# A change to a kernel

A Trainium2 kernel in raw Bass. Each change is traced through the code before it is run; then its result is given, and at the end why.

## The inputs

From the reference program:

~~~python
kernel_name = 'mk_sandwich_d1_jaxref_r8_345f2d'
~~~

The reference program's inputs, by name, type and shape:

~~~text
L0_attn_x: float32 [4, 256, 256]
L0_attn_norm_w: float32 [256]
L0_attn_in_proj_w: float32 [1024, 256]
L0_attn_conv_w: float32 [512, 1, 4]
L0_attn_conv_b: float32 [512]
L0_attn_x_proj_w: float32 [33, 512]
L0_attn_dt_w: float32 [512, 1]
L0_attn_dt_b: float32 [512]
L0_attn_A_log: float32 [512, 16]
L0_attn_D_param: float32 [512]
L0_attn_out_proj_w: float32 [256, 512]
L0_ffn_router_weight: float32 [32, 256]
L0_ffn_e_bias: float32 [32]
L0_ffn_Wg: float32 [32, 176, 256]
L0_ffn_Wu: float32 [32, 176, 256]
L0_ffn_Wd: float32 [32, 256, 176]
L0_ffn_sWg: float32 [352, 256]
L0_ffn_sWu: float32 [352, 256]
L0_ffn_sWd: float32 [256, 352]
~~~

## The kernel

This version passes the check below. Parts that the changes do not touch are left out, as marked.

~~~python
import math
from contextlib import ExitStack
import concourse.bass as bass
import numpy as np
from concourse import mybir
ALU = mybir.AluOpType
ACT = mybir.ActivationFunctionType
AX = mybir.AxisListType
F32 = mybir.dt.float32
F32R = mybir.dt.float32r
BF16 = mybir.dt.bfloat16
F16 = mybir.dt.float16
I32 = mybir.dt.int32
P = 128
BATCH, SEQ, D = 4, 256, 256
TOK = BATCH * SEQ
NT = TOK // P
HALF = 512
NH = TOK // HALF
TPH = NT // NH
KD = D // P
DI = 512
NQ = DI // P
NS = 16
KC = 4
NX = 2 * NS + 1
EPS = 1e-5
E, I, SI = 32, 176, 352
NG, TKG, TOPK = 8, 4, 8
GE = E // NG
SCALE = 2.5
NBS = (SI + P - 1) // P
WB = 2 * KD * P + D
RING = 3
assert NBS == RING
LEAD = NH * NBS
HI = I // 2
GU = 2 * I
WE = KD * GU + 2 * D
HR = P // 2
HALVES = (TOK * TOPK + E * (HR - 1)) // HR
TILES = (HALVES + 1) // 2
SLOTS = TILES
# ... lines 44 to 50 stand in the diff
BOUNDED = "DVE takes the minimum with the last expert, and a sum of zeros and ones is not negative"
TILE_WORK = XG * ROW + 2 * KD * P + 4 * I + 4 * P + YB * D + 4 * SLOTS + YB
NOWHERE = 2.0 ** 20
# ... lines 54 to 65 stand in the diff
OFF_CB = OFF_CONV + NQ * KC
OFF_XP = OFF_CB + NQ
# ... lines 68 to 70 left out
OFF_DP = OFF_AL + NQ * NS
OFF_RW = OFF_DP + NQ
# ... lines 73 to 79 stand in the diff
            return ctx.enter_context(nc.sbuf_tensor(name, shape, dt))
        def sem(name):
            return ctx.enter_context(nc.semaphore(name))
        x_sb = sb("x_sb", [P, NT, D])
        x1 = sb("x1", [P, NT, D])
        par = sb("par", [P, NPAR])
        idn = sb("idn", [P, P])
        eb = sb("eb", [P, E])
        stats = sb("stats", [P, NT, 6])
        mv = sb("mv", [P, NT, 2])
# ... lines 90 to 98 stand in the diff
            def sbe(name, shape, dt=F32):
                return early.enter_context(nc.sbuf_tensor(name, shape, dt))
# ... lines 101 to 133 left out
        with ExitStack() as routing:
            def sbr(name, shape, dt=F32):
                return routing.enter_context(nc.sbuf_tensor(name, shape, dt))
# ... lines 137 to 139 left out
            xn2 = sbr("xn2", [P, NT, D])
            xfh = sbr("xfh", [P, KD, TOK], F32R)
            xfl = sbr("xfl", [P, KD, TOK], F32R)
            rwh = sbr("rwh", [P, KD, E], F32R)
            rwl = sbr("rwl", [P, KD, E], F32R)
            wh = sbr("wh", [P, RING, WB], F32R)
            wl = sbr("wl", [P, RING, WB], F32R)
            sg = sbr("sg", [P, 2, HALF])
# ... lines 148 to 161 stand in the diff
            ct = sbr("ct", [P, 8, E])
            pos8 = sbr("pos8", [P, NT * TOPK])
            hi8 = sbr("hi8", [P, NT * TOPK], F16)
            lo8 = sbr("lo8", [P, NT * TOPK], F16)
            ones = sbr("ones", [P, NT * E])
        sfc = rt[:, 9, :]
        scores = rt[:, 10, :]
# ... lines 169 to 185 left out
        ps = ctx.enter_context(nc.psum_tensor("ps", [P, 8, HALF], F32))
        def pair(k):
            return ps[:, 2 * k:2 * k + 2, :].rearrange("p a b -> p (a b)")
        rows_d = nc.dram_tensor("token_rows", [TOK, ROW], F32, kind="Internal").ap()
        y_d = nc.dram_tensor("expert_rows", [YROWS, D], F32, kind="Internal").ap()
        b_scratch = nc.dram_tensor("b_scratch", [NS, TOK], F32, kind="Internal").ap()
# ... lines 192 to 200 left out
        dve_step = sem("dve_step")
# ... lines 202 to 234 left out
        s_cb = sem("c_broadcast_done")
        s_hc = sem("hc_ready")
# ... lines 237 to 243 stand in the diff
        s_var3 = sem("variance3_ready")
        s_xf = sem("xf_ready")
        s_tp2 = sem("xf_transposed")
        s_lg = sem("logits_done")
        s_sc = sem("scores_ready")
        s_cmb = sem("combine_ready")
        s_rwh = sem("router_weights_high_ready")
        s_rwl = sem("router_weights_low_ready")
        s_scT = sem("scores_transposed")
        s_xh = sem("xf_high_ready")
        s_xl = sem("xf_low_ready")
        s_g = sem("gate_done")
        s_u = sem("up_done")
        s_d = sem("down_done")
        s_sg = sem("silu_gate_ready")
        s_h = sem("h_ready")
        s_hh = sem("h_high_ready")
        s_hl = sem("h_low_ready")
# ... lines 262 to 269 stand in the diff
        s_dest = sem("destinations_ready")
        s_crow = sem("token_weights_stored")
        s_mask = sem("chosen_experts_ready")
        s_rank = sem("ranks_ready")
        s_oh = sem("one_hots_ready")
        s_ohi = sem("tile_one_hots_ready")
        s_hit = sem("token_one_hots_ready")
        s_ohm = sem("one_hots_summed")
# ... lines 278 to 283 left out
        s_rows = sem("token_rows_stored")
# ... lines 285 to 308 left out
        def _(sp):
# ... lines 310 to 336 left out
            sp.dma_start(csum[:], sums_d).then_inc(s_con, 16)
            sp.wait_ge(s_dbu, NS * NQ - 1)
            sp.wait_ge(s_scan, NS * NQ - 1)
            for b in range(RING):
                sp.dma_start(wraw[:, b, :], w_shared[b]).then_inc(s_wld[b], 16)
            def load_expert(e):
                sp.dma_start(wexp[:, e * WE:(e + 1) * WE], w_exp[e]).then_inc(s_wx[e // GROUP_E], 16)
            for e in range(EARLY_E):
                load_expert(e)
            sp.wait_ge(s_yz, NQ + 1)
            sp.wait_ge(s_o, NT)
# ... lines 348 to 363 stand in the diff
            sp.wait_ge(s_dn, TILES)
            yt = y_d.rearrange("(p t k) d -> p t k d", p=P, t=NT)
            for t in range(NT):
                sp.dma_start(yall[:, t, :, :], yt[:, t, :, :]).then_inc(s_fl[t], 16)
            ot = out.rearrange("b s d -> (b s) d").rearrange("(t p) d -> p t d", p=P)
            for c in range(NT // 2):
                sp.wait_ge(s_fin, 2 * c + 2)
                sp.dma_start(ot[:, 2 * c:2 * c + 2, :], x1[:, 2 * c:2 * c + 2, :]).then_inc(s_out, 16)
            sp.wait_ge(s_out, 16 * (NT // 2))
        @block.tensor
        def _(pe):
            def keep_warm(n, bank, moving, cols):
                for _ in range(n):
                    mm = nc.tensor.matmul(ps[:, bank, 0:cols], idn[:], moving, start=True, stop=True)
                return mm
# ... lines 379 to 450 left out
            for q in range(NQ):
                for k in range(4):
# ... lines 453 to 456 left out
                    if k == 1 and q:
                        pe.wait_ge(s_yz, q)
# ... lines 459 to 464 left out
                with pe.Fori(1, 4) as j:
                    for k in range(4):
                        c_bcast(4 * j + k, (s_hc, 4 * j + (NS * q + k)))
# ... lines 468 to 518 stand in the diff
                    mm = nc.tensor.transpose(ps[:, ROUTER_BANK, t * E:(t + 1) * E], scoresT[:, t * P:(t + 1) * P],
                                             idn[0:E, 0:E])
                mm.then_inc(s_scT, 1)
            def ranks():
                pe.wait_ge(s_mask, 1)
                pe.wait_ge(s_mz, 1)
                pe.wait_ge(s_scc, 1)
                pe.wait_ge(s_con, 32)
                nc.tensor.matmul(ps[:, ROUTER_BANK, 0:(NT + 1) * E], csum[:, 0, :], mask[:], start=True, stop=False,
                                 skip_group_check=True)
                for t in range(NT):
                    rest = mask[:, t * E:(t + 1) * E].rearrange("p (a e) -> p a e", a=1).to_broadcast([P, NT - t, E])
                    mm = nc.tensor.matmul(ps[:, ROUTER_BANK, (t + 1) * E:(NT + 1) * E].rearrange("p (a e) -> p a e", e=E),
                                          csum[:, 1, :], rest, start=False, stop=(t == NT - 1), skip_group_check=True)
                mm.then_inc(s_rank, 1)
# ... lines 534 to 541 stand in the diff
                        mm = nc.tensor.matmul(ps[:, ROUTER_BANK, first:first + SLOTS], lo[:, k, :], hi[:, k, :],
# ... lines 543 to 614 stand in the diff
                pe.wait_ge(s_gat[j % XG], 16 * (j // XG + 1))
# ... lines 616 to 642 left out
            def tile_down(j, at):
# ... lines 644 to 646 left out
                for k in range(2):
                    for h in range(2):
                        mm = nc.tensor.matmul(ps[h * HR:(h + 1) * HR, YBB[j % 2], 0:D],
                                              hT[0:HI, j % 2, k * P + h * HR:k * P + (h + 1) * HR],
                                              second[0:HI, j % WBUF, KD * GU + k * D:KD * GU + (k + 1) * D] if h else
                                              wexp[0:HI, bass.ds(at + (KD * GU + k * D), D)], start=(k == 0),
# ... lines 653 to 659 stand in the diff
                if j % 8 == 0:
# ... lines 661 to 683 left out
        def _(act):
# ... lines 685 to 775 left out
            def w_high(slot, wait_load, wait_down):
                act.wait_ge(s_wld[slot], wait_load)
# ... lines 778 to 791 stand in the diff
                    act.wait_ge(s_h, step - 1)
                nc.scalar.activation(sg[:, par2, :], ps[:, GATE_BANK[par2], :], ACT.Silu).then_inc(s_sg, 1)
            def h_high(par2, step, first=False):
                act.wait_ge(s_h, step + 1)
                if not first:
                    act.wait_ge(s_d, step - 1)
                nc.scalar.copy(hh[:, par2, :], hbuf[:, par2, :]).then_inc(s_hh, 1)
            act.wait_ge(s_scan, NS * NQ)
# ... lines 800 to 856 stand in the diff
                if j >= 2:
                    act.wait_ge(s_gu, j - 1)
                nc.scalar.copy(xt[:, j % 2, :], ps[:, XTB[j % 2], 0:KD * P]).then_inc(s_xt, 1)
# ... lines 860 to 864 left out
            def copy_weights(j, at):
# ... lines 866 to 869 left out
                nc.scalar.copy(second[:, j % WBUF, :], wexp[:, bass.ds(at, WE)]).then_inc(s_sec, 1)
            def second_experts(j):
                _, ats = nc.values_load_multi_w_load_instructions(tw[0:1, SLOTS + j:SLOTS + j + 8], engines=[act.engine],
# ... lines 873 to 883 stand in the diff
                    copy_weights(j + 1, ats[(j + 1) % 8])
# ... lines 885 to 887 left out
            def expert_norm(t):
                act.wait_ge(s_nmr, t + 1)
                nc.scalar.activation(x1[:, t, :], x1[:, t, :], ACT.Identity, scale=rstd[:, t:t + 1],
                                     bias=nmr[:, t:t + 1]).then_inc(s_nrm, 1)
            for t in range(NT):
                act.wait_ge(s_var4, t + 1)
                nc.scalar.activation(sd[:, t:t + 1], mv[:, t, 1:2], ACT.Sqrt).then_inc(s_sd4, 1)
# ... lines 895 to 898 left out
        def _(pool):
# ... lines 900 to 997 left out
            def two_ranks(t):
                pool.wait_ge(s_fl[t], 16)
# ... lines 1000 to 1005 stand in the diff
                if t >= 2:
# ... lines 1007 to 1010 left out
        def _(dve):
            count = [0]
            def after(ins):
# ... lines 1014 to 1036 stand in the diff
                for t in range(g * TPH, (g + 1) * TPH):
                    last = nc.vector.bn_stats(stats[:, t, :], x_sb[:, t, :])
                after(last)
                for t in range(g * TPH, (g + 1) * TPH):
                    last = nc.vector.bn_aggr(mv[:, t, :], stats[:, t, :])
                after(last)
                after(nc.vector.tensor_scalar(dv[:, ts, 0], mv[:, ts, 1], EPS, None, ALU.add))
                nc.vector.scalar_tensor_tensor(out=dv[:, ts, 1], in0=dv[:, ts, 0], scalar=EPS, in1=mv[:, ts, 1],
                                               op0=ALU.mult, op1=ALU.add).then_inc(s_var, 1)
# ... lines 1046 to 1145 left out
            for h in range(NH):
                cols = slice(h * HALF, (h + 1) * HALF)
                dve.wait_ge(s_scan, NS * NQ)
                dve.wait_ge(s_cb, NS * NQ)
                nc.vector.tensor_tensor(hs[:, 3, cols], hs[:, 3, cols], ps[:, 4 + h, :], ALU.mult).then_inc(s_hc, 1)
            def gate_last(h):
                cols = slice(h * HALF, (h + 1) * HALF)
                dve.wait_ge(s_y, NS * NQ + h)
# ... lines 1154 to 1215 stand in the diff
                return a.rearrange("p (t g e) -> p t g e", t=NT, g=NG)
            dve.wait_ge(s_wout, 32)
            dve.wait_ge(s_scT, 1)
# ... lines 1219 to 1221 left out
            def v(slot, part):
                return rt[:, slot, part * W:(part + 1) * W].rearrange("p (t g) -> p t g", t=NT)
            def pairs(part):
                return rt[:, 1, 2 * part * W:2 * (part + 1) * W].rearrange("p (t g e) -> p t g e", t=NT, g=NG)
            even, odd = r4(sfc)[:, :, :, 0:GE:2], r4(sfc)[:, :, :, 1:GE:2]
            nc.vector.tensor_tensor(pairs(0), even, odd, ALU.max)
            after(nc.vector.tensor_tensor(pairs(1), even, odd, ALU.min))
            nc.vector.tensor_tensor(v(2, 0), pairs(0)[:, :, :, 0], pairs(0)[:, :, :, 1], ALU.max)
            nc.vector.tensor_tensor(v(2, 1), pairs(0)[:, :, :, 0], pairs(0)[:, :, :, 1], ALU.min)
# ... lines 1231 to 1236 stand in the diff
            after(nc.vector.memset(rt[:, 5, 0:NT * NG].rearrange("p (t g) -> p t g", t=NT)[:, :, TKG:NG], NO_SCORE))
# ... lines 1238 to 1244 stand in the diff
            after(nc.vector.tensor_tensor(r4(rt[:, 4, :]), r4(sfc), gm, ALU.mult))
# ... lines 1246 to 1252 stand in the diff
                                               in_to_replace=rt[:, 5, t * TOPK:(t + 1) * TOPK],
                                               in_values=rt[:, 4, t * E:(t + 1) * E], imm_value=MARK)
# ... lines 1255 to 1260 stand in the diff
                                                 op0=ALU.is_equal, op1=ALU.mult))
            after(nc.vector.tensor_reduce(rt[:, 5, 0:NT], r3(rt[:, 7, :]), AX.X, ALU.add))
# ... lines 1263 to 1265 left out
            nc.vector.scalar_tensor_tensor(out=cwd[:, :, 0:E], in0=r3(rt[:, 7, :]), scalar=SCALE, in1=inv,
                                           op0=ALU.mult, op1=ALU.mult).then_inc(s_cmb, 1)
# ... lines 1268 to 1274 stand in the diff
            dve.wait_ge(s_rank, 1)
            after(nc.vector.tensor_scalar(tiles, count_ps, HR / 2 - 0.5, 1.0 / HR, ALU.add, ALU.mult))
# ... lines 1277 to 1293 left out
            def one_hot(dst, first, n, values):
                src = iotas[:, first * TOPK:(first + n) * TOPK].rearrange("p (s k) -> p s k", k=TOPK)
                val = values.rearrange("p (a k) -> p a k", a=1).to_broadcast([P, n, TOPK])
# ... lines 1297 to 1307 stand in the diff
            after(last)
            nc.vector.tensor_reduce(ct[0:SLOTS, 7, 0:2], ct[0:SLOTS, 5:7, :], AX.X, ALU.add).then_inc(s_tec, 1)
            slot_ps = ps[:, ROUTER_BANK, (NT + 1) * E:(NT + 1) * E + SLOTS]
            expert_ps = ps[0:1, UP_BANK[0], 0:2 * SLOTS].rearrange("a (h j) -> a h j", h=2)
            dve.wait_ge(s_ohm, NT)
            nc.vector.tensor_scalar(gidx[:], slot_ps, 1.0, 1.0, ALU.max, ALU.subtract).then_inc(s_idx, 1)
            nc.vector.tensor_scalar(zpad[:], slot_ps, 0.0, NOWHERE, ALU.is_equal, ALU.mult).then_inc(s_pad, 1)
            dve.wait_ge(s_tem, 1)
            nc.vector.tensor_scalar(te[:].rearrange("a (j h) -> a h j", h=2), expert_ps, E - 1.0, None, ALU.min)
            nc.vector.tensor_scalar(tw[:].rearrange("a (h j) -> a h j", h=2), expert_ps, E - 1.0, float(WE), ALU.min,
                                    ALU.mult).then_inc(s_te, 1)
            GUB, THB, YBB = (0, 1), (4, 5), (7, 6)
# ... lines 1320 to 1386 left out
def kernel(**inputs):
# ... lines 1388 to 1394 left out
    params = np.concatenate([
        rows(a("attn_norm_w"), KD).reshape(P, -1),
        rows(a("attn_conv_w").reshape(DI, KC), NQ).reshape(P, -1),
        rows(a("attn_conv_b"), NQ).reshape(P, -1),
        rows(a("attn_x_proj_w").T, NQ).reshape(P, -1),
        rows(a("attn_dt_w"), NQ).reshape(P, -1),
# ... lines 1401 to 1404 left out
    ], axis=1)
# ... lines 1406 to 1412 left out
    gate_up = np.concatenate([a("ffn_Wg"), a("ffn_Wu")], axis=1).transpose(0, 2, 1)
    down = np.zeros((E, P, 2, D), np.float32)
    down[:, :HI] = a("ffn_Wd").transpose(0, 2, 1).reshape(E, 2, HI, D).transpose(0, 2, 1, 3)
    w_exp = np.concatenate([gate_up.reshape(E, KD, P, GU).transpose(0, 2, 1, 3).reshape(E, P, KD * GU),
# ... lines 1417 to 1423 stand in the diff
    sel_row = np.zeros((NX, P), np.float32)
# ... lines 1425 to 1448 left out
~~~

## The check

Each version is built for the chip and then run in the instruction-level simulator with its race detector on. The run must end, and the outputs must be finite and agree with the reference within bounds. A version can fail by a data race, a semaphore race, a deadlock, NaN or inf, wrong values, a read of memory that it has not written, or a refusal by the build. The simulator fills memory that was never written with NaN and refuses most reads of bytes that still belong to an earlier tile.

## Change 1, to the kernel above

~~~diff
--- before.py
+++ after.py
@@ -44,7 +44,7 @@
 AHEAD = 4
 assert TILES % AHEAD == 0
 ROW = D + 2 * E
-EARLY_E, SECOND_E, THIRD_E = 13, 20, 28
+EARLY_E, SECOND_E = 13, 20
 GROUP_E = 4
 XG, YB, WBUF = 4, 4, 4
 BIG = 1.5 * 2 ** 23
@@ -54,12 +54,15 @@
 YROWS = TOK * TOPK
 GATE_BANK, UP_BANK = (4, 7), (5, 6)
 ROUTER_BANK = UP_BANK[1]
-LOGIT_BANK = (ROUTER_BANK, 1)
+LOGIT_BANK = (1, 3)
 IN_ORDER = (0, 1, 2, 4, 3, 5, 6, 7)
 IN_SLOT = (2, 3, 0, 2, 1, 0, 3, 2)
 QUARTER = TOK // 4
 WARM_START, WARM_BETWEEN, WARM_IN_PROJ, WARM_SOFTPLUS, WARM_SCAN = 6, 8, 4, 5, 5
-WARM_INDEX, WARM_STEP, WARM_TILES = 8, 2, 12
+WARM_TILES = 8
+OHB = 3
+PAIR = 2
+NPAIR = NT // PAIR
 MARK, NO_SCORE = -3.0e38, 3.0e38
 OFF_NW = 0
 OFF_CONV = OFF_NW + KD
@@ -73,7 +76,8 @@
 OFF_TOK = OFF_RW + KD * E
 OFF_LANE64 = OFF_TOK + NT
 OFF_IOTA = OFF_LANE64 + 1
-NPAR = OFF_IOTA + 2
+OFF_EPS = OFF_IOTA + 2
+NPAR = OFF_EPS + 1
 def build(nc, x, w_in, params, w_out, e_bias, w_shared, w_exp, ident_d, sel_row_d, sel_c_d, sums_d, iotas_d, out):
     with ExitStack() as ctx:
         def sb(name, shape, dt=F32):
@@ -90,9 +94,12 @@
         sd = sb("sd", [P, NT])
         rstd = sb("rstd", [P, NT])
         nmr = sb("nmr", [P, NT])
+        nm1 = sb("nm1", [P, NT])
+        nm2 = sb("nm2", [P, NT])
         dv = sb("dv", [P, NT, 2])
         sdv = sb("sdv", [P, NT, 2])
         rdv = sb("rdv", [P, NT, 2])
+        mv2, sd2, rstd2 = dv, sdv[:, :, 0], sdv[:, :, 1]
         a_sb = sb("a_sb", [P, NQ * NS])
         csum = sb("csum", [P, 2, P], BF16)
         with ExitStack() as early:
@@ -148,14 +155,13 @@
             hbuf = sbr("hbuf", [P, 2, HALF])
             hh = sbr("hh", [P, 2, HALF], F32R)
             hl = sbr("hl", [P, 2, HALF], F32R)
-            sumsT = sbr("sumsT", [P, KD, TOK])
-            used = EARLY_E * WE + 3 * RING * WB + TOK + NT * D + 2 * KD * TOK + 2 * KD * E + 8 * HALF + KD * TOK
+            used = EARLY_E * WE + 3 * RING * WB + TOK + NT * D + 2 * KD * TOK + 2 * KD * E + 8 * HALF
             sbr("late_experts", [P, E * WE - used])
             iotas = sbr("iotas", [P, (P + SLOTS) * TOPK], F16)
-            lo1 = sbr("lo1", [P, 2, P * TOPK], F16)
-            hi1 = sbr("hi1", [P, 2, SLOTS * TOPK], F16)
-            hit = sbr("hit", [P, 2, SLOTS * TOPK], F16)
-            sbr("tile_work", [P, TILE_WORK - (P + SLOTS) * TOPK // 2 - (P + 2 * SLOTS) * TOPK])
+            lo1 = sbr("lo1", [P, OHB, P * TOPK], F16)
+            hi1 = sbr("hi1", [P, OHB, SLOTS * TOPK], F16)
+            hit = sbr("hit", [P, OHB, SLOTS * TOPK], F16)
+            sbr("tile_work", [P, TILE_WORK - ((P + SLOTS) + OHB * (P + 2 * SLOTS)) * TOPK // 2])
             rt = sbr("rt", [P, 11, NT * E])
             cwd = sbr("cwd", [P, NT, 2 * E])
             mask = sbr("mask", [P, (NT + 1) * E], BF16)
@@ -237,7 +243,6 @@
         s_y = sem("y_added")
         s_yz = sem("yz_ready")
         s_o = sem("out_proj_done")
-        s_r = sem("last_residual_sum_ready")
         s_sd2 = sem("deviation2_ready")
         s_sd3 = sem("deviation3_ready")
         s_var2 = sem("variance2_ready")
@@ -262,8 +267,9 @@
         s_wld = [sem(f"expert_weights_loaded{k}") for k in range(RING)]
         s_wh = sem("w_high_ready")
         s_wl = sem("w_low_ready")
-        s_acc = sem("sums_copied")
-        s_tp3 = sem("sums_transposed")
+        s_nm = sem("norm2_scales_ready")
+        s_m1 = sem("norm1_shift_ready")
+        s_x2 = sem("x2_shifted")
         s_ysh = sem("shared_sums_ready")
         s_scc = sem("scores_copied")
         s_mz = sem("mask_padding_zeroed")
@@ -348,16 +354,18 @@
             sp.dma_start(iotas[:], iotas_d).then_inc(s_con, 16)
             sp.wait_ge(s_wl, NBS)
             load_expert(EARLY_E)
+            rows_t = rows_d.rearrange("(t p) c -> p t c", p=P)
+            for g in range(NH):
+                ts = slice(g * TPH, (g + 1) * TPH)
+                sp.wait_ge(s_xf, TPH * (g + 1))
+                sp.dma_start(rows_t[:, ts, 0:D], xn2[:, ts, :]).then_inc(s_rows, 16)
             sp.wait_ge(s_u, LEAD)
             sp.wait_ge(s_rows, 32)
             for e in range(EARLY_E + 1, SECOND_E):
                 load_expert(e)
             sp.wait_ge(s_d, LEAD)
             sp.wait_ge(s_tx, 3)
-            for e in range(SECOND_E, THIRD_E):
-                load_expert(e)
-            sp.wait_ge(s_tp3, NT)
-            for e in range(THIRD_E, E):
+            for e in range(SECOND_E, E):
                 load_expert(e)
             for k in range(YB):
                 sp.wait_ge(s_sca[k], 16 * ((TILES - k + YB - 1) // YB))
@@ -468,51 +476,55 @@
                         y_add((k - 1) % 4, (s_hc, 4 * j + (NS * q + k)))
                         if k == 2:
                             y_skip(q, j)
+            def tile_sum(t):
+                return ps[:, t // PAIR, t % PAIR * D:(t % PAIR + 1) * D]
             def out_proj(t, blocks):
                 for q in blocks:
-                    mm = nc.tensor.matmul(ps[:, t, 0:D], sz[:, q, t * P:(t + 1) * P], wout[:, q, :],
-                                          start=(q == 0), stop=(q == NQ - 1))
+                    mm = nc.tensor.matmul(tile_sum(t), sz[:, q, t * P:(t + 1) * P], wout[:, q, :],
+                                          start=(q == 0), stop=(q == NQ - 1), skip_group_check=True)
                 return mm
             def y_add_half(h):
                 pe.wait_ge(s_hc, NS * NQ + h)
                 nc.tensor.matmul(ps[:, 6 + h, :], idn[:], hs[:, 3, h * HALF:(h + 1) * HALF], start=False, stop=True,
                                  skip_group_check=True).then_inc(s_y, 1)
+            def transpose_xf(g):
+                for t in range(g * PAIR, (g + 1) * PAIR):
+                    pe.wait_ge(s_xf, t + 1)
+                    for k in range(KD):
+                        mm = nc.tensor.transpose(ps[:, g, t % PAIR * D + k * P:t % PAIR * D + (k + 1) * P],
+                                                 xn2[:, t, k * P:(k + 1) * P], idn[:])
+                mm.then_inc(s_tp2, 1)
             pe.wait_ge(s_wout, 32)
             y_add_half(0)
             pe.wait_ge(s_scan, NS * NQ)
             out_proj(0, range(NQ - 1))
+            y_add_half(1)
             pe.wait_ge(s_yz, NQ)
             out_proj(0, [NQ - 1]).then_inc(s_o, 1)
             for t in range(1, TPH):
                 out_proj(t, range(NQ)).then_inc(s_o, 1)
-            y_add_half(1)
             out_proj(TPH, range(NQ - 1))
             pe.wait_ge(s_yz, NQ + 1)
             out_proj(TPH, [NQ - 1]).then_inc(s_o, 1)
-            for t in range(TPH + 1, NT):
-                out_proj(t, range(NQ)).then_inc(s_o, 1)
-            def transpose_xf(g):
-                for t in range(g * TPH, (g + 1) * TPH):
-                    pe.wait_ge(s_xf, t + 1)
-                    for k in range(KD):
-                        mm = nc.tensor.transpose(ps[:, 2 * k + g, (t % TPH) * P:(t % TPH + 1) * P],
-                                                 xn2[:, t, k * P:(k + 1) * P], idn[:])
-                mm.then_inc(s_tp2, 1)
+            out_proj(TPH + 1, range(NQ)).then_inc(s_o, 1)
+            transpose_xf(0)
+            out_proj(TPH + 2, range(NQ)).then_inc(s_o, 1)
+            out_proj(TPH + 3, range(NQ)).then_inc(s_o, 1)
+            transpose_xf(1)
             def from_parts(dst, high, low, cols, x_wait=None):
                 parts = [(w, xfh, k) for k in range(KD) for w in (high, low)] + [(high, xfl, k) for k in range(KD)]
                 for n, (w, r, k) in enumerate(parts):
-                    if x_wait is not None and r is xfh and w is high:
-                        pe.wait_ge(s_xh, x_wait + k + 1)
-                    if x_wait is not None and r is xfl:
-                        pe.wait_ge(s_xl, x_wait + k + 1)
+                    if x_wait is not None and n == 0:
+                        pe.wait_ge(s_xh, x_wait)
+                    if x_wait is not None and r is xfl and k == 0:
+                        pe.wait_ge(s_xl, x_wait)
                     mm = nc.tensor.matmul(dst, w[k], r[:, k, cols], start=(n == 0), stop=(n == len(parts) - 1),
                                           skip_group_check=True)
                 return mm
             def logits(h):
-                pe.wait_ge(s_xl, KD * (h + 1))
                 pe.wait_ge(s_rwl, 1)
                 from_parts(ps[0:E, LOGIT_BANK[h], :], [rwh[:, k, :] for k in range(KD)], [rwl[:, k, :] for k in range(KD)],
-                           slice(h * HALF, (h + 1) * HALF)).then_inc(s_lg, 1)
+                           slice(h * HALF, (h + 1) * HALF), NPAIR // NH * (h + 1)).then_inc(s_lg, 1)
             def transpose_scores():
                 pe.wait_ge(s_sc, NH)
                 for t in range(NT):
@@ -534,8 +546,8 @@
             def slot_tokens():
                 first = (NT + 1) * E
                 for t in range(NT):
-                    lo = lo1[:, t % 2, :].rearrange("p (s k) -> p k s", k=TOPK)
-                    hi = hit[:, t % 2, :].rearrange("p (s k) -> p k s", k=TOPK)
+                    lo = lo1[:, t % OHB, :].rearrange("p (s k) -> p k s", k=TOPK)
+                    hi = hit[:, t % OHB, :].rearrange("p (s k) -> p k s", k=TOPK)
                     pe.wait_ge(s_hit, t + 1)
                     pe.wait_ge(s_oh, t + 1)
                     for k in range(TOPK):
@@ -543,72 +555,59 @@
                                               start=(t == 0 and k == 0), stop=(t == NT - 1 and k == TOPK - 1),
                                               skip_group_check=True)
                     mm.then_inc(s_ohm, 1)
-                    keep_warm(WARM_STEP, GATE_BANK[0], idn[:], P)
+                    if t == 1:
+                        shared_down(3)
+                    if t == 4:
+                        shared_down(4)
             def tile_experts():
                 pe.wait_ge(s_tec, 1)
+                pe.wait_ge(s_h, LEAD)
                 for h in range(2):
                     mm = nc.tensor.matmul(ps[0:1, UP_BANK[0], h * SLOTS:(h + 1) * SLOTS], ct[0:SLOTS, 7, h:h + 1],
                                           idn[0:SLOTS, 0:SLOTS], start=True, stop=True, skip_group_check=True)
                 mm.then_inc(s_tem, 1)
-            def three(dst, w_cols, rhs_h, rhs_l, slot, start, stop):
-                for n, (w, r) in enumerate(((wh, rhs_h), (wh, rhs_l), (wl, rhs_h))):
-                    mm = nc.tensor.matmul(dst, w[:, slot, w_cols], r, start=(start and n == 0), stop=(stop and n == 2),
-                                          skip_group_check=True)
-                return mm
-            def gate_up(half, par2, slot, b, step, up_bank, up_wait, first=False, x_wait=None, between=None):
+            def gate_up(i):
+                half, par2, slot = i // NBS, i % 2, i % NBS
                 cols = slice(half * HALF, (half + 1) * HALF)
-                pe.wait_ge(s_wl, b + 1)
-                if not first:
-                    pe.wait_ge(s_sg, step - 1)
+                pe.wait_ge(s_wl, slot + 1)
+                if i >= 2:
+                    pe.wait_ge(s_sg, i - 1)
                 def weights(w, which):
                     return [w[:, slot, (which * KD + k) * P:(which * KD + k + 1) * P] for k in range(KD)]
-                from_parts(ps[:, GATE_BANK[par2], :], weights(wh, 0), weights(wl, 0), cols, x_wait).then_inc(s_g, 1)
-                if between is not None:
-                    between()
-                if up_wait is not None:
-                    pe.wait_ge(*up_wait)
-                from_parts(ps[:, up_bank, :], weights(wh, 1), weights(wl, 1), cols).then_inc(s_u, 1)
-            def down(half, par2, slot, steps, first, last):
-                pe.wait_ge(s_hl, steps)
-                for dblk in range(KD):
-                    mm = three(ps[:, 2 * dblk + half, :], slice(2 * KD * P + dblk * P, 2 * KD * P + (dblk + 1) * P),
-                               hh[:, par2, :], hl[:, par2, :], slot, first, last)
+                from_parts(ps[:, GATE_BANK[par2], :], weights(wh, 0), weights(wl, 0), cols,
+                           NPAIR // NH * (half + 1)).then_inc(s_g, 1)
+                if i:
+                    pe.wait_ge(s_h, i)
+                from_parts(ps[:, UP_BANK[0], :], weights(wh, 1), weights(wl, 1), cols).then_inc(s_u, 1)
+            def shared_down(i):
+                half, par2, slot = i // NBS, i % 2, i % NBS
+                pe.wait_ge(s_hl, i + 1)
+                for t in range(TPH):
+                    rows = slice(t * P, (t + 1) * P)
+                    for n, (h, w) in enumerate(((hh, wh), (hh, wl), (hl, wh))):
+                        mm = nc.tensor.matmul(tile_sum(half * TPH + t), h[:, par2, rows],
+                                              w[:, slot, 2 * KD * P:2 * KD * P + D], start=(slot == 0 and n == 0),
+                                              stop=(slot == NBS - 1 and n == 2), skip_group_check=True)
                 mm.then_inc(s_d, 1)
-            def shared_down(i):
-                down(i // NBS, i % 2, i % NBS, i + 1, i % NBS == 0, False)
-            transpose_xf(0)
-            keep_warm(WARM_BETWEEN, 1, idn[:], P)
-            pe.wait_ge(s_r, 1)
-            def transpose_sums(h):
-                pe.wait_ge(s_acc, KD * (h + 1))
-                for t in range(h * TPH, (h + 1) * TPH):
-                    for k in range(KD):
-                        bank, col = 2 * (t % TPH // 2) + h, t % 2 * D + k * P
-                        mm = nc.tensor.transpose(ps[:, bank, col:col + P], sumsT[:, k, t * P:(t + 1) * P], idn[:])
-                    mm.then_inc(s_tp3, 1)
-            for i in range(LEAD):
-                if i == NBS:
-                    logits(1)
-                    transpose_scores()
-                    shared_down(i - 1)
-                gate_up(i // NBS, i % 2, i % NBS, i % NBS, i, UP_BANK[0], (s_h, i) if i else None, i < 2,
-                        None if i else 0)
-                if i == 0:
-                    logits(0)
-                if i == NBS - 1:
-                    transpose_xf(1)
-                if i == LEAD - 1:
-                    ranks()
-                if i and i != NBS:
-                    shared_down(i - 1)
-                if i == NBS + 1:
-                    transpose_sums(0)
-            shared_down(LEAD - 1)
-            pe.wait_ge(s_sg, LEAD)
-            keep_warm(WARM_INDEX, GATE_BANK[0], idn[:], P)
+            logits(0)
+            transpose_xf(2)
+            gate_up(0)
+            transpose_xf(3)
+            logits(1)
+            transpose_scores()
+            gate_up(1)
+            gate_up(2)
+            shared_down(0)
+            gate_up(3)
+            shared_down(1)
+            ranks()
+            gate_up(4)
+            shared_down(2)
+            gate_up(5)
             slot_tokens()
             tile_experts()
-            transpose_sums(1)
+            shared_down(5)
+            pe.wait_ge(s_sg, LEAD)
             keep_warm(WARM_TILES, GATE_BANK[0], idn[:], P)
             GUB, XTB, THB, YBB = (0, 1), (2, 3), (4, 5), (7, 6)
             def rows_in(j):
@@ -653,7 +652,7 @@
                                               stop=(k == 1), skip_group_check=True)
                 mm.then_inc(s_dn, 1)
             pe.wait_ge(s_te, 1)
-            pe.wait_ge(s_ysh, NT)
+            pe.wait_ge(s_ysh, NPAIR)
             rows_in(0)
             held = []
             for j in range(TILES):
@@ -778,14 +777,26 @@
                 if wait_down is not None:
                     act.wait_ge(s_d, wait_down)
                 nc.scalar.copy(wh[:, slot, :], wraw[:, slot, :]).then_inc(s_wh, 1)
-            def deviation(g, s_v, s_dev):
-                ts = slice(g * TPH, (g + 1) * TPH)
-                act.wait_ge(s_v, g + 1)
-                nc.scalar.activation(sd[:, ts], mv[:, ts, 1], ACT.Sqrt).then_inc(s_dev, 1)
+            eps = par[:, OFF_EPS:OFF_EPS + 1]
+            def deviation1(g):
+                ts = slice(g * PAIR, (g + 1) * PAIR)
+                act.wait_ge(s_var2, g + 1)
+                nc.scalar.activation(sd[:, ts], mv[:, ts, 1], ACT.Sqrt, bias=eps).then_inc(s_sd2, 1)
+            def deviation2(g):
+                ts = slice(g * PAIR, (g + 1) * PAIR)
+                act.wait_ge(s_var3, g + 1)
+                nc.scalar.activation(sd2[:, ts], mv2[:, ts, 1], ACT.Sqrt, bias=eps).then_inc(s_sd3, 1)
+            def norm_x2(g):
+                act.wait_ge(s_nm, g + 1)
+                for t in range(g * PAIR, (g + 1) * PAIR):
+                    nc.scalar.activation(xn2[:, t, :], x_sb[:, t, :], ACT.Identity, scale=rstd2[:, t:t + 1],
+                                         bias=nm2[:, t:t + 1]).then_inc(s_xf, 1)
+            def pair_columns(x, g):
+                return x[:, :, g * PAIR * P:(g + 1) * PAIR * P].rearrange("p k (t c) -> p t k c", t=PAIR)
             def x_high(g):
                 act.wait_ge(s_tp2, g + 1)
-                for k in range(KD):
-                    nc.scalar.copy(xfh[:, k, g * HALF:(g + 1) * HALF], ps[:, 2 * k + g, :]).then_inc(s_xh, 1)
+                nc.scalar.copy(pair_columns(xfh, g), ps[:, g, :].rearrange("p (t k c) -> p t k c", t=PAIR, k=KD)
+                               ).then_inc(s_xh, 1)
             def silu_gate(par2, step, first=False):
                 act.wait_ge(s_g, step + 1)
                 if not first:
@@ -800,57 +811,58 @@
             for b in range(NBS):
                 w_high(b, 16, None)
             nc.scalar.copy(rwh[:], par[:, OFF_RW:OFF_RW + KD * E].rearrange("p (k e) -> p k e", k=KD)).then_inc(s_rwh, 1)
-            deviation(0, s_var2, s_sd2)
-            deviation(0, s_var3, s_sd3)
+            nc.scalar.preload_act_table_set("sqrt_and_others")
+            deviation1(0)
+            deviation2(0)
+            deviation1(1)
+            norm_x2(0)
+            deviation2(1)
+            deviation1(2)
+            norm_x2(1)
             x_high(0)
-            deviation(1, s_var2, s_sd2)
-            rows_t = rows_d.rearrange("(t p) c -> p t c", p=P)
-            def store_rows(g):
-                ts = slice(g * TPH, (g + 1) * TPH)
-                act.wait_ge(s_xf, TPH * (g + 1))
-                nc.scalar.dma_start(rows_t[:, ts, 0:D], xn2[:, ts, :]).then_inc(s_rows, 16)
-            def copy_sums(h):
-                act.wait_ge(s_d, NBS * (h + 1))
-                for k in range(KD):
-                    nc.scalar.copy(sumsT[:, k, h * HALF:(h + 1) * HALF], ps[:, 2 * k + h, :]).then_inc(s_acc, 1)
-            def shared_out(h):
-                for t in range(h * TPH, (h + 1) * TPH):
-                    bank, col = 2 * (t % TPH // 2) + h, t % 2 * D
-                    act.wait_ge(s_tp3, t // 2 * 2 + 2)
-                    nc.scalar.copy(x1[:, t, :], ps[:, bank, col:col + D]).then_inc(s_ysh, 1)
-            store_rows(0)
-            for i in range(LEAD):
-                silu_gate(i % 2, i, i < 2)
-                if i == 1:
-                    deviation(1, s_var3, s_sd3)
-                if i == NBS - 1:
-                    x_high(1)
-                h_high(i % 2, i, i < 2)
-                if i == NBS - 1:
-                    for h in range(NH):
-                        act.wait_ge(s_lg, h + 1)
-                        nc.scalar.activation(scoresT[:, h * HALF:(h + 1) * HALF], ps[0:E, LOGIT_BANK[h], :],
-                                             ACT.Sigmoid).then_inc(s_sc, 1)
-                    store_rows(1)
-                if i == NBS:
-                    act.wait_ge(s_scT, 1)
-                    nc.scalar.copy(scores, ps[:, ROUTER_BANK, 0:NT * E]).then_inc(s_scc, 1)
-                if i == NBS + 1:
-                    copy_sums(0)
-            shared_out(0)
-            act.wait_ge(s_cmb, 1)
-            act.wait_ge(s_dest, 1)
-            nc.scalar.dma_start(rows_t[:, :, D:ROW], cwd[:]).then_inc(s_crow, 16)
+            deviation2(2)
+            deviation1(3)
+            norm_x2(2)
+            x_high(1)
+            deviation2(3)
+            nc.scalar.preload_act_table_set("sigmoid_and_others")
+            norm_x2(3)
+            def scores_half(h):
+                act.wait_ge(s_lg, h + 1)
+                nc.scalar.activation(scoresT[:, h * HALF:(h + 1) * HALF], ps[0:E, LOGIT_BANK[h], :],
+                                     ACT.Sigmoid).then_inc(s_sc, 1)
+            def shared_out(g):
+                act.wait_ge(s_d, NBS * (g * PAIR // TPH + 1))
+                nc.scalar.copy(x1[:, g * PAIR:(g + 1) * PAIR, :], ps[:, g, :].rearrange("p (t d) -> p t d", t=PAIR)
+                               ).then_inc(s_ysh, 1)
             def token_one_hots(t):
                 act.wait_ge(s_ohi, t + 1)
-                if t >= 2:
-                    act.wait_ge(s_ohm, t - 1)
-                nc.scalar.activation(hit[:, t % 2, :], hi1[:, t % 2, :], ACT.Copy,
+                if t >= OHB:
+                    act.wait_ge(s_ohm, t - OHB + 1)
+                nc.scalar.activation(hit[:, t % OHB, :], hi1[:, t % OHB, :], ACT.Copy,
                                      scale=par[:, OFF_TOK + t:OFF_TOK + t + 1]).then_inc(s_hit, 1)
-            copy_sums(1)
+            scores_half(0)
+            x_high(2)
+            x_high(3)
+            scores_half(1)
+            nc.scalar.preload_act_table_set("silu_and_others")
+            silu_gate(0, 0, True)
+            act.wait_ge(s_scT, 1)
+            nc.scalar.copy(scores, ps[:, ROUTER_BANK, 0:NT * E]).then_inc(s_scc, 1)
+            for i in range(1, LEAD):
+                silu_gate(i % 2, i, i < 2)
+                h_high((i - 1) % 2, i - 1, i < 3)
+                if i == LEAD - 2:
+                    act.wait_ge(s_cmb, 1)
+                    act.wait_ge(s_dest, 1)
+                    nc.scalar.dma_start(rows_d.rearrange("(t p) c -> p t c", p=P)[:, :, D:ROW], cwd[:]).then_inc(s_crow, 16)
             for t in range(NT):
                 token_one_hots(t)
-            shared_out(1)
+                if t == 2:
+                    h_high((LEAD - 1) % 2, LEAD - 1)
+                if t == 4:
+                    shared_out(0)
+                    shared_out(1)
             GUB, XTB = (0, 1), (2, 3)
             def copy_rows(j):
                 act.wait_ge(s_tx, j + 1)
@@ -873,11 +885,19 @@
                                                                   min_val=0, max_val=(E - 1) * WE,
                                                                   skip_runtime_bounds_check_because=BOUNDED)
                 return ats
+            def shift_x2(t):
+                if t == 0:
+                    act.wait_ge(s_m1, 1)
+                nc.scalar.activation(x_sb[:, t, :], x_sb[:, t, :], ACT.Identity, bias=nm1[:, t:t + 1]).then_inc(s_x2, 1)
             act.wait_ge(s_te, 1)
             ats = second_experts(0)
             copy_weights(0, ats[0])
+            shared_out(2)
+            shared_out(3)
             copy_rows(0)
             for j in range(TILES):
+                if YB <= j < YB + NT:
+                    shift_x2(j - YB)
                 if j + 1 < TILES:
                     if (j + 1) % 8 == 0:
                         ats = second_experts(j + 1)
@@ -1000,6 +1020,7 @@
                 nc.gpsimd.tensor_tensor(part[:, t, :], yall[:, t, 6, :], yall[:, t, 7, :], ALU.add).then_inc(s_p2, 1)
             def residual(t):
                 pool.wait_ge(s_nrm, t + 1)
+                pool.wait_ge(s_x2, t + 1)
                 nc.gpsimd.tensor_tensor(x1[:, t, :], x_sb[:, t, :], x1[:, t, :], ALU.add).then_inc(s_fin, 1)
             for t in range(NT):
                 two_ranks(t)
@@ -1014,23 +1035,6 @@
                 count[0] += 1
                 ins.then_inc(dve_step, 1)
                 dve.wait_ge(dve_step, count[0])
-            def aggregate(g, s_ready):
-                for t in range(g * TPH, (g + 1) * TPH):
-                    last = nc.vector.bn_aggr(mv[:, t, :], stats[:, t, :])
-                after(last)
-                ts = slice(g * TPH, (g + 1) * TPH)
-                nc.vector.tensor_scalar(mv[:, ts, 1], mv[:, ts, 1], EPS, None, ALU.add).then_inc(s_ready, 1)
-            def moments(src, g, s_ready):
-                for t in range(g * TPH, (g + 1) * TPH):
-                    last = nc.vector.bn_stats(stats[:, t, :], src(t))
-                after(last)
-                aggregate(g, s_ready)
-            def inverse(g, s_dev):
-                ts = slice(g * TPH, (g + 1) * TPH)
-                dve.wait_ge(s_dev, g + 1)
-                after(nc.vector.reciprocal(rstd[:, ts], sd[:, ts]))
-            def normed(dst, src, t):
-                return nc.vector.tensor_scalar(dst, src, mv[:, t, 0:1], rstd[:, t:t + 1], ALU.subtract, ALU.mult)
             def both_norms(g):
                 ts = slice(g * TPH, (g + 1) * TPH)
                 dve.wait_ge(s_x[g], 16)
@@ -1154,62 +1158,74 @@
                 nc.vector.tensor_tensor(sz[:, NQ - 1, cols], ps[:, 6 + h, :], sz[:, NQ - 1, cols],
                                         ALU.mult).then_inc(s_yz, 1)
             gate_last(0)
-            def resid(t):
-                dve.wait_ge(s_o, t + 1)
-                return nc.vector.tensor_tensor(x1[:, t, :], ps[:, t, 0:D], x1[:, t, :], ALU.add)
-            def norm_sum(g):
-                inverse(g, s_sd2)
-                for t in range(g * TPH, (g + 1) * TPH):
-                    last = normed(x1[:, t, :], x1[:, t, :], t)
-                return last
-            def norm_x2(g):
-                inverse(g, s_sd3)
-                for t in range(g * TPH, (g + 1) * TPH):
-                    normed(xn2[:, t, :], x_sb[:, t, :], t).then_inc(s_xf, 1)
+            nc.vector.memset(ones[:], 1.0)
+            nc.vector.memset(mask[:, NT * E:(NT + 1) * E], 0.0).then_inc(s_mz, 1)
+            gate_last(1)
+            def pair_of(g):
+                return range(g * PAIR, (g + 1) * PAIR)
+            def attn_sum(g):
+                for t in pair_of(g):
+                    dve.wait_ge(s_o, t + 1)
+                    after(nc.vector.tensor_tensor(x1[:, t, :], ps[:, t // PAIR, t % PAIR * D:(t % PAIR + 1) * D], x1[:, t, :],
+                                                  ALU.add))
+                    last = nc.vector.bn_stats(stats[:, t, :], x1[:, t, :])
+                after(last)
+                for t in pair_of(g):
+                    last = nc.vector.bn_aggr(mv[:, t, :], stats[:, t, :])
+                last.then_inc(s_var2, 1)
             def make_x2(g):
-                for t in range(g * TPH, (g + 1) * TPH):
-                    last = nc.vector.tensor_tensor(x_sb[:, t, :], x_sb[:, t, :], x1[:, t, :], ALU.add)
-                return last
+                ts = slice(g * PAIR, (g + 1) * PAIR)
+                dve.wait_ge(s_sd2, g + 1)
+                after(nc.vector.reciprocal(rstd[:, ts], sd[:, ts]))
+                for t in pair_of(g):
+                    last = nc.vector.scalar_tensor_tensor(out=x_sb[:, t, :], in0=x1[:, t, :], scalar=rstd[:, t:t + 1],
+                                                          in1=x_sb[:, t, :], op0=ALU.mult, op1=ALU.add)
+                after(last)
+                for t in pair_of(g):
+                    last = nc.vector.bn_stats(stats[:, t, :], x_sb[:, t, :])
+                after(last)
+                for t in pair_of(g):
+                    last = nc.vector.bn_aggr(mv2[:, t, :], stats[:, t, :])
+                last.then_inc(s_var3, 1)
+            def norm2_scales(g):
+                ts = slice(g * PAIR, (g + 1) * PAIR)
+                dve.wait_ge(s_sd3, g + 1)
+                after(nc.vector.reciprocal(rstd2[:, ts], sd2[:, ts]))
+                nc.vector.scalar_tensor_tensor(out=nm2[:, ts], in0=mv2[:, ts, 0], scalar=-1.0, in1=rstd2[:, ts],
+                                               op0=ALU.mult, op1=ALU.mult).then_inc(s_nm, 1)
             def x_low(g):
-                for k in range(KD):
-                    cols = slice(g * HALF, (g + 1) * HALF)
-                    dve.wait_ge(s_xh, KD * g + k + 1)
-                    nc.vector.tensor_tensor(xfl[:, k, cols], ps[:, 2 * k + g, :], xfh[:, k, cols].bitcast(F32),
-                                            ALU.subtract).then_inc(s_xl, 1)
-            def shared_step(par2, step):
+                dve.wait_ge(s_xh, g + 1)
+                cols = slice(g * PAIR * P, (g + 1) * PAIR * P)
+                nc.vector.tensor_tensor(xfl[:, :, cols].rearrange("p k (t c) -> p t k c", t=PAIR),
+                                        ps[:, g, :].rearrange("p (t k c) -> p t k c", t=PAIR, k=KD),
+                                        xfh[:, :, cols].bitcast(F32).rearrange("p k (t c) -> p t k c", t=PAIR),
+                                        ALU.subtract).then_inc(s_xl, 1)
+            def shared_step(step):
                 dve.wait_ge(s_sg, step + 1)
                 dve.wait_ge(s_u, step + 1)
                 if step >= 2:
                     dve.wait_ge(s_hl, step - 1)
-                nc.vector.tensor_tensor(hbuf[:, par2, :], ps[:, UP_BANK[0], :], sg[:, par2, :], ALU.mult).then_inc(s_h, 1)
+                nc.vector.tensor_tensor(hbuf[:, step % 2, :], ps[:, UP_BANK[0], :], sg[:, step % 2, :],
+                                        ALU.mult).then_inc(s_h, 1)
             dve.wait_ge(s_x1, NT)
-            dve.wait_ge(s_yz, NQ)
-            nc.vector.memset(ones[:], 1.0)
-            nc.vector.memset(mask[:, NT * E:(NT + 1) * E], 0.0).then_inc(s_mz, 1)
-            for t in range(TPH):
-                after(resid(t))
-                last = nc.vector.bn_stats(stats[:, t, :], x1[:, t, :])
-            after(last)
-            aggregate(0, s_var2)
-            gate_last(1)
-            after(norm_sum(0))
-            after(make_x2(0))
-            moments(lambda t: x_sb[:, t, :], 0, s_var3)
-            norm_x2(0)
-            for t in range(TPH, NT):
-                last = resid(t)
-            last.then_inc(s_r, 1)
+            attn_sum(0)
+            make_x2(0)
+            attn_sum(1)
+            norm2_scales(0)
+            make_x2(1)
+            attn_sum(2)
+            norm2_scales(1)
+            make_x2(2)
             x_low(0)
-            dve.wait_ge(s_r, 1)
-            moments(lambda t: x1[:, t, :], 1, s_var2)
-            after(norm_sum(1))
-            shared_step(0, 0)
-            after(make_x2(1))
-            moments(lambda t: x_sb[:, t, :], 1, s_var3)
-            shared_step(1, 1)
-            norm_x2(1)
-            shared_step(0, 2)
+            attn_sum(3)
+            norm2_scales(2)
             x_low(1)
+            make_x2(3)
+            norm2_scales(3)
+            nc.vector.scalar_tensor_tensor(out=nm1[:], in0=mv[:, :, 0], scalar=-1.0, in1=rstd[:], op0=ALU.mult,
+                                           op1=ALU.mult).then_inc(s_m1, 1)
+            x_low(2)
+            x_low(3)
             def r3(a):
                 return a.rearrange("p (t e) -> p t e", t=NT)
             def r4(a):
@@ -1231,6 +1247,7 @@
             after(nc.vector.tensor_tensor(v(2, 2), pairs(1)[:, :, :, 0], pairs(1)[:, :, :, 1], ALU.max))
             after(nc.vector.tensor_tensor(v(2, 3), v(2, 1), v(2, 2), ALU.max))
             after(nc.vector.tensor_tensor(v(3, 0), v(2, 0), v(2, 3), ALU.add))
+            shared_step(0)
             for t in range(NT):
                 last = nc.vector.max(rt[:, 5, t * NG:(t + 1) * NG], v(3, 0)[:, t, :])
             after(last)
@@ -1238,7 +1255,7 @@
             for t in range(NT):
                 last = nc.vector.match_replace(out=v(3, 1)[:, t, :], in_to_replace=rt[:, 5, t * NG:(t + 1) * NG],
                                                in_values=v(3, 0)[:, t, :], imm_value=MARK)
-            shared_step(1, 3)
+            shared_step(1)
             after(last)
             after(nc.vector.tensor_scalar(v(2, 0), v(3, 1), MARK, None, ALU.is_equal))
             gm = rt[:, 2, 0:W].rearrange("p (t g e) -> p t g e", t=NT, e=1).to_broadcast([P, NT, NG, GE])
@@ -1246,7 +1263,7 @@
             after(nc.vector.tensor_scalar(rt[:, 4, :], rt[:, 4, :], 0.0, None, ALU.add))
             for t in range(NT):
                 last = nc.vector.max(rt[:, 5, t * TOPK:(t + 1) * TOPK], rt[:, 4, t * E:(t + 1) * E])
-            shared_step(0, 4)
+            shared_step(2)
             after(last)
             for t in range(NT):
                 last = nc.vector.match_replace(out=rt[:, 6, t * E:(t + 1) * E],
@@ -1255,6 +1272,7 @@
             after(last)
             chosen = rt[:, 6, :]
             nc.vector.tensor_scalar(mask[:, 0:NT * E], chosen, MARK, None, ALU.is_equal).then_inc(s_mask, 1)
+            shared_step(3)
             dve.wait_ge(s_mask, 1)
             dve.wait_ge(s_scc, 1)
             after(nc.vector.scalar_tensor_tensor(out=rt[:, 7, :], in0=chosen, scalar=MARK, in1=scores,
@@ -1268,7 +1286,7 @@
             after(nc.vector.tensor_tensor_scan(rt[:, 8, :], ones[:], mask[:, 0:NT * E], 0.0, ALU.mult, ALU.add))
             nc.vector.tensor_scalar(cwd[:, :, E:2 * E], r3(rt[:, 8, :]), par[:, OFF_LANE64:OFF_LANE64 + 1], None,
                                     ALU.add).then_inc(s_dest, 1)
-            shared_step(1, 5)
+            shared_step(4)
             count_ps = ps[:, ROUTER_BANK, NT * E:(NT + 1) * E]
             rank_ps = ps[:, ROUTER_BANK, 0:NT * E]
             tiles, upto, base = ct[:, 0, :], ct[:, 1, :], ct[:, 2, :]
@@ -1297,11 +1315,13 @@
                 return nc.vector.tensor_tensor(dst.rearrange("p (s k) -> p s k", k=TOPK), src, val, ALU.is_equal)
             dve.wait_ge(s_con, 32)
             for t in range(NT):
-                if t >= 2:
-                    dve.wait_ge(s_ohm, t - 1)
+                if t >= OHB:
+                    dve.wait_ge(s_ohm, t - OHB + 1)
                 ks = slice(t * TOPK, (t + 1) * TOPK)
-                one_hot(hi1[:, t % 2, :], P, SLOTS, hi8[:, ks]).then_inc(s_ohi, 1)
-                one_hot(lo1[:, t % 2, :], 0, P, lo8[:, ks]).then_inc(s_oh, 1)
+                one_hot(hi1[:, t % OHB, :], P, SLOTS, hi8[:, ks]).then_inc(s_ohi, 1)
+                one_hot(lo1[:, t % OHB, :], 0, P, lo8[:, ks]).then_inc(s_oh, 1)
+                if t == 1:
+                    shared_step(5)
             for h in range(2):
                 last = nc.vector.tensor_scalar(ct[0:SLOTS, 5 + h, :], upto[0:SLOTS, :],
                                                par[0:SLOTS, OFF_IOTA + h:OFF_IOTA + h + 1], None, ALU.is_le)
@@ -1417,7 +1437,8 @@
                             down.reshape(E, P, 2 * D)], axis=2)
     tokens = np.arange(P, dtype=np.float32)[:, None] + P * np.arange(NT, dtype=np.float32)[None, :] + 1
     lane = np.arange(P, dtype=np.float32)[:, None]
-    params = np.concatenate([params, tokens, NT * TOPK * lane - 1, 2 * lane, 2 * lane + 1], axis=1)
+    params = np.concatenate([params, tokens, NT * TOPK * lane - 1, 2 * lane, 2 * lane + 1,
+                             np.full((P, 1), EPS, np.float32)], axis=1)
     sums = np.stack([np.triu(np.ones((P, P)), 1), np.ones((P, P))], axis=1).astype(ml_dtypes.bfloat16)
     counted = np.concatenate([np.arange(1, P + 1), np.arange(SLOTS)])
     iotas = np.tile(np.repeat(counted, TOPK).astype(np.float16), (P, 1))
~~~

### Trace

1. Hunks in order.
   - Constants: `THIRD_E` is dropped, `LOGIT_BANK` becomes (1, 3), and `OHB`, `PAIR` = 2 and `NPAIR` = 4 are new.
   - `par` gains an EPS column.
   - SBUF: `nm1`, `nm2` and views `mv2`, `sd2`, `rstd2` over `dv`/`sdv`; `sumsT` is removed; the one-hot buffers have three slots.
   - Semaphores: `s_r`, `s_acc`, `s_tp3` go; `s_nm`, `s_m1`, `s_x2` come.
   - SP stores the `xn2` rows and loads experts in fewer stages.
   - PE: `tile_sum` places two tiles in one bank; `transpose_xf` works on pairs in banks 0-3; `from_parts` waits differ; `logits` loses its leading `s_xl` wait; `shared_down` writes token-major sums; the schedule is flattened.
   - ACT: deviations with an EPS bias, `norm_x2`, `x_high` per bank, table preloads, `shared_out` per pair, `shift_x2`.
   - Pool: `residual` waits `s_x2`.
   - DVE: `attn_sum`, `make_x2`, `norm2_scales`, `x_low` per pair, shared steps moved.
   - Host: the EPS column.

2. SBUF space. `sumsT` took KD*TOK = 2048 floats, and `used` drops the same term, so `late_experts` grows by 2048. `tile_work` subtracts ((P+SLOTS) + 3*(P+2*SLOTS))*TOPK/2 floats, which are exactly the F16 buffers `iotas`, `lo1`, `hi1`, `hit`. The totals stay level. `nm1`, `nm2` and one column add 17 floats per partition.

3. Are the aliases written before they are read? `mv2` is `dv`, written by `bn_aggr(mv2[:, t, :])` before `s_var3`. `sd2` is written by `deviation2(g)` after `s_var3 >= g+1`. `rstd2` is written by the reciprocal under `after(...)` before `nm2`. Nothing printed after `both_norms` reads the old contents of `dv`.

4. Output-projection banks. Tile 0 occupies bank 0 columns 0:256 and tile 1 columns 256:512. `out_proj(0)` finishes before `out_proj(1)` starts with start=True. Cleared bits on a finished group change no data. For tiles 4 and 5 in bank 2, `out_proj(TPH, [NQ - 1])` likewise finishes first. But does PE write bank 0 for tile 1 while DVE reads tile 0? `attn_sum(0)` waits `s_o >= 1` and then reads `ps[:, 0, 0:256]`; PE goes straight on to `out_proj(1, range(NQ))` in the same bank with no wait. The columns are disjoint, but the Trainium skill's PSUM page says two engines in one bank and quadrant at once collide whatever the columns. Nothing orders this pair: DVE needs only `s_o` = 1, and PE needs nothing from `attn_sum`. The same holds for tiles 2/3, 4/5 and 6/7. This is a possible bank conflict already.

5. `transpose_xf(0)` writes bank 0 after `s_xf >= 1`. That comes from `norm_x2(0)`, which follows `s_nm`, and DVE raised `s_nm` after `attn_sum(0)`. Its old contents have been read. The chain for g=1, 2, 3 is the same: `s_xf` 2g+1 implies that `attn_sum(g)` is finished.

6. `x_high(g)` waits `s_tp2 >= g+1`, reads all of bank g, and raises `s_xh`. `x_low(g)` waits `s_xh >= g+1` and reads bank g too, raising `s_xl`. Who next writes bank 1? PE runs `logits(0)` right after `transpose_xf(1)`, with `LOGIT_BANK[0]` = 1. It waits `s_rwl >= 1`; `from_parts` at n == 0 waits `s_xh >= 2`, since NPAIR//NH*(0+1) = 2. Then n = 0, 1, 2, 3 (the `xfh` parts) are written to `ps[0:32, 1, :]` with start=True at n=0. `pe.wait_ge(s_xl, x_wait)` is reached only at n = 4, where `r is xfl and k == 0`.

7. Does another line hold n=0 back until `x_low(1)` has read? DVE order is `x_low(0)`, `attn_sum(3)`, `norm2_scales(2)`, `x_low(1)`. PE's last prior waits are `s_xf >= 4` and the `s_o` work; `s_xf` = 4 needs only `norm2_scales(1)`, ahead of `x_low(0)`. `s_rwl`'s increment is in left-out lines; it concerns router weights and cannot stand for `x_low(1)` in the printed DVE sequence. The removed line `pe.wait_ge(s_xl, KD * (h + 1))` would have held the first matmul back. Both PE's write and DVE's read of bank 1, partitions 0-31, all 512 columns, are released by the same `s_xh` = 2, with no edge between them. The same bytes are written and read unordered, so `xfl` could also become logits minus `xfh`.

8. `logits(1)` repeats it in bank 3: n=0 waits `s_xh >= 4`, `x_low(3)` reads bank 3 after `s_xh >= 4`, and `s_xl >= 4` is waited for only at n=4. `gate_up` writes banks 4, 7 and 5, where the late `s_xl` wait guards only an SBUF operand.

9. Shared sums. In `shared_down(0)` with slot 0, tile 0 runs n=0 start=True on bank 0 columns 0:256, then n=1, 2. Tile 1 then runs n=0 start=True on columns 256:512 of the same bank. On the skill's PSUM page a start matmul clears the written bits of the whole 2 KiB bank in its quadrants. Tile 0's bits are now clear. `shared_down(1)` with start=False then overwrites tile 0's slot-0 sum rather than adding. Tile 1 is kept. All even tiles 0, 2, 4, 6 lose the first block of the shared expert: finite but wrong. This is certain on every schedule that gets there.

10. Deadlock check. `gate_up(1)` needs `s_h >= 1`, from `shared_step(0)`, which follows `s_scT`, already issued by `transpose_scores`. `gate_up(3)` needs `s_h` 3 from `shared_step(2)`, which needs `s_u` 3 and `s_hl` 1. `ranks` needs `s_mask`, raised before `shared_step(3)`. `gate_up(5)` needs `s_h` 5 from `shared_step(4)`, which needs `s_u` 5. `shared_down(3)` inside `slot_tokens` needs `s_hl` 4, from `h_high(3)` at i=4. At t=2, ACT's `h_high(5)` needs `s_h` 6 from DVE after its t=1 one-hots and `s_d` 4 from PE after t=1. No cycle shows.

11. One-hot ring. For t >= 3 DVE waits `s_ohm >= t-2`, so slot 0 at t=3 waits for PE's t=0; ACT uses the same count for `hit`. These are matched to three slots.

12. Ranking. The tile pairs in step 4 are a possible bank overlap and come earliest. The `logits(0)` overlap with `x_low(1)` in step 7 touches the same bytes, has no ordering edge, and comes well before `shared_down`. The lost partial sums in step 9 would give wrong values if the run got past the race. The forecast is that the race detector stops the version with a PSUM race between PE and DVE.

Verdict before the run: it fails with a data race (chance of passing: 3 in 100).

### Result

The version failed with a data race.

~~~text
PsumBankConflict: PSUM bank conflict (core 0): DVE READ(ps) and the earlier PE WRITE(ps) both use PSUM bank 0, partitions 0-31, and nothing orders them: the earlier instruction is PE instruction #430 and engine DVE is only synchronized with PE instructions through #426.
Prior Instruction I-770 :  PE Matmult out=[dt.float32@ps_set+256:[[4096, 128], [1, 256]]] in=[dt.float32@wout_set+768:[[1024, 128], [1, 256]], dt.float32@sz_set+3200:[[4096, 128], [1, 128]]] start_tensor_calc=False stop_tensor_calc=True tile_size=(128, 128) tile_position=(0, 0)  update:S[out_proj_done]++1
Current Instruction I-8094 : DVE TensorTensor wait:S[out_proj_done]>=1 out=[dt.float32@x1_set:[[2048, 128], [1, 256]]] in=[dt.float32@ps_set:[[4096, 128], [1, 256]], dt.float32@x1_set:[[2048, 128], [1, 256]]] op=AluOpType.add  update:S[dve_step]++1
~~~

## Trying a fix

Step 4 found it: PE #430, `ps_set+256`, ends `out_proj(1)`; DVE's `out_proj_done` >= 1 reaches only #426. `attn_sum(g)` must await both tiles. The patch also mends steps 6-8 (`s_xl` before `logits`) and step 9 (one start per bank).

~~~diff
--- before.py
+++ after.py
@@ -523,4 +523,5 @@
                 return mm
             def logits(h):
+                pe.wait_ge(s_xl, NPAIR // NH * (h + 1))
                 pe.wait_ge(s_rwl, 1)
                 from_parts(ps[0:E, LOGIT_BANK[h], :], [rwh[:, k, :] for k in range(KD)], [rwl[:, k, :] for k in range(KD)],
@@ -587,5 +588,6 @@
                     for n, (h, w) in enumerate(((hh, wh), (hh, wl), (hl, wh))):
                         mm = nc.tensor.matmul(tile_sum(half * TPH + t), h[:, par2, rows],
-                                              w[:, slot, 2 * KD * P:2 * KD * P + D], start=(slot == 0 and n == 0),
+                                              w[:, slot, 2 * KD * P:2 * KD * P + D],
+                                              start=(slot == 0 and n == 0 and t % PAIR == 0),
                                               stop=(slot == NBS - 1 and n == 2), skip_group_check=True)
                 mm.then_inc(s_d, 1)
@@ -1165,6 +1167,6 @@
                 return range(g * PAIR, (g + 1) * PAIR)
             def attn_sum(g):
+                dve.wait_ge(s_o, (g + 1) * PAIR)
                 for t in pair_of(g):
-                    dve.wait_ge(s_o, t + 1)
                     after(nc.vector.tensor_tensor(x1[:, t, :], ps[:, t // PAIR, t % PAIR * D:(t % PAIR + 1) * D], x1[:, t, :],
                                                   ALU.add))
~~~

Both tiles of a bank finish before DVE reads it, and `x_low` leaves banks 1 and 3 before `logits` writes. The even tile's start clears the bank, so the odd tile overwrites first and both then accumulate. The new waits close no cycle: six tiles precede `transpose_xf(0)`, all eight precede `transpose_xf(1)`, and `x_low(1)` needs nothing from `logits(0)`. The main risk is the early memsets of `ones` and `mask`, whose space likely overlaps left-out early buffers. Chance of passing: 77 in 100.

The patched version failed with a data race.

~~~text
PsumBankConflict: PSUM bank conflict (core 0): Activation READ(ps) and the earlier DVE READ(ps) both use PSUM bank 6, partitions 0-31, and nothing orders them: the earlier instruction is DVE instruction #266 and engine Activation is only synchronized with DVE instructions through #265. Two engines may not access one 2048-byte PSUM bank within the same 32-partition quadrant at the same time, reads included and whether or not their bytes overlap (here partitions 0-127 on DVE and 0-127 on Activation): the bank is one single-ported RAM per partition and the hardware does not arbitrate. On trn2 the NEFF runs to completion and NRT reports TRAINIUM_NC_ERROR_TYPE_PSUM_COLLISION (NRT_EXEC_COMPLETED_WITH_ERR, code 1004), a colliding read can return corrupted data and a colliding Activation or DVE write is mostly dropped; measured for every pairing of a PE write, an Activation read or write and a DVE read or write in one block, clean across quadrants and across banks. Order the two with a semaphore wait, or put them on different banks. (neuron-cc's scheduler fences such pairs, in a pass concour
~~~

### A second try, on top of the first

The first fault is gone; one that it hid shows. After the scan ACT reads bank 6 in only one place, the `scores` copy after `s_scT`. DVE #266 is likely the read in left-out lines after `dve.wait_ge(s_scT, 1)`, with #265 as `x_low(3)`, which ACT knows through `logits(1)` and `s_scT`. Both readers are thus released by `s_scT` alone. Before the change `h_high` at step 3 ran first and waited `s_h` >= 4, raised by a `shared_step` behind DVE's read; the change moved the copy ahead of every such wait. The message is cut at its end. A repair can order the two reads. `s_scc` already marks the finished copy, and the copy needs only PE's work, so DVE can wait for it before reading.

~~~diff
--- before.py
+++ after.py
@@ -1235,4 +1235,5 @@
             dve.wait_ge(s_wout, 32)
             dve.wait_ge(s_scT, 1)
+            dve.wait_ge(s_scc, 1)
             ebb = eb[:].rearrange("p (a e) -> p a e", a=1).to_broadcast([P, NT, E])
             after(nc.vector.tensor_tensor(r3(sfc), r3(ps[:, ROUTER_BANK, 0:NT * E]), ebb, ALU.add))
~~~

ACT reads bank 6 first and raises `s_scc`, then DVE reads. No cycle forms: the copy follows `silu_gate(0, 0, True)`, which needs `s_g` 1 from `gate_up(0)`, issued before `transpose_scores`, and nothing from DVE beyond `x_low(3)`. `ranks` still waits for both readers through `s_mask` and `s_scc`. What remains is a third hidden fault in the moved schedule, such as a race in left-out Pool lines. Chance of passing: 80 in 100.

The patched version passed the check.

The pass confirms that no reported conflict is left. It tests neither the `logits` wait nor the start flag alone, and the patched version was not run on a chip. The last context line of the second patch prints the read that the try called left out: DVE adds `ebb` to `ps[:, ROUTER_BANK, 0:NT * E]`, which is bank 6. The new wait stands before it, and the conflict went away; that this add is #266 fits the message, though the left-out lines do not allow a count. The patch cures both conflicts. It gives up DVE's sum of a pair's first tile beside PE's second, and puts DVE's read after ACT's copy. Copying `scores` after `h_high(0, 0, True)` would also order the two.

## Why change 1 failed

The deciding rule is on the Trainium skill's PSUM page and in the second run's message: two engines must not access one bank and quadrant at once, whatever the columns. Before the change `ps[:, t, 0:D]` gave each tile its own bank, so PE's next tile lay elsewhere.

The same rule covers two reads: the page measured a ScalarE read against a VectorE read of one bank and found the same error. Before the change, the `s_h` wait in `h_high` kept ACT's copy of `scores` behind DVE's read.

The page measured overlapping accesses at disjoint columns too, with error 1004 and mostly wrong data for reads. A chip run whose accesses overlap would be harmed; this kernel on a chip is not run.

The trace in hindsight. The forecast was right. Step 4 decided it and found the exact pair reported, and step 12 ranked this overlap earliest.

The trace did not look at ACT's `scores` copy against DVE's read of bank 6, which the change also left unordered. The first repaired run stopped there.

The logits overlap of steps 6 to 8 and the lost partial sums of step 9 follow from code and page, but no run showed either: both were mended in the first try. In the patched version `logits` waits for `s_xl` first, and `t % PAIR == 0` in the start flag means that a half's shared sums clear each bank's written bits only once, at the even tile's first matmul.

Step 3 on `dv` and step 10 on who raises `s_hl` rest partly on left-out lines.

To carry over. When a change packs two PSUM tiles that share a quadrant into one bank, check that the reader of the first tile waits for the second tile's last matmul, or that PE waits for the reader; also check that the second tile's start flag does not clear bits of a sum still to be continued. When it moves a read of PSUM forward, check which waits had kept that read apart from another engine's reads and writes in the same bank and quadrant.
